# A change to a kernel

A Trainium2 kernel in Tile for eight cores. Each change is traced through the code before it is run; then its result is given, and at the end why.

## The inputs

From the reference program:

~~~python
kernel_name = 'mk_hybrid_d1_jaxref_r8_59172a'
~~~

The reference program's inputs, by name, type and shape, before any split over the cores:

~~~text
L0_attn_a_x: bfloat16 [8, 512, 128]
L0_attn_a_Wq: bfloat16 [128, 128]
L0_attn_a_bq: bfloat16 [128]
L0_attn_a_Wk: bfloat16 [128, 128]
L0_attn_a_bk: bfloat16 [128]
L0_attn_a_Wv: bfloat16 [128, 128]
L0_attn_a_bv: bfloat16 [128]
L0_attn_a_Wo: bfloat16 [128, 128]
L0_attn_a_bo: bfloat16 [128]
L0_attn_a_rel_emb: bfloat16 [32, 16]
L0_attn_b_Wq: bfloat16 [128, 128]
L0_attn_b_bq: bfloat16 [128]
L0_attn_b_Wk: bfloat16 [128, 128]
L0_attn_b_bk: bfloat16 [128]
L0_attn_b_Wv: bfloat16 [128, 128]
L0_attn_b_bv: bfloat16 [128]
L0_attn_b_Wp: bfloat16 [128, 128]
L0_attn_b_bp: bfloat16 [128]
L0_ffn_gate_w: bfloat16 [128, 8]
L0_ffn_gate_b: bfloat16 [8]
L0_ffn_w1: bfloat16 [8, 128, 512]
L0_ffn_b1: bfloat16 [8, 512]
L0_ffn_w2: bfloat16 [8, 512, 128]
L0_ffn_b2: bfloat16 [8, 128]
L0_ffn_ws1: bfloat16 [128, 512]
L0_ffn_bs1: bfloat16 [512]
L0_ffn_ws2: bfloat16 [512, 128]
L0_ffn_bs2: bfloat16 [128]
~~~

## The kernel

This version passes the check below.

~~~python
import math
import ml_dtypes
import numpy as np
from concourse import bass, mybir
AF = mybir.ActivationFunctionType
ALU = mybir.AluOpType
AX = mybir.AxisListType
F32 = mybir.dt.float32
BF16 = mybir.dt.bfloat16
P = 128
NB = 4
H = 16
EPS = 1e-5
MASK = -30000.0
SHIFT = 70.0
SCALE = 8 ** (-0.5)
def input_shard_spec():
    return {"L0_attn_a_x": (("core_a", "core_b", "hbm"), None, None)}
def _consts():
    bf = ml_dtypes.bfloat16
    ident = np.eye(P, dtype=np.float32)
    e = np.zeros((P, 512), np.float32)
    for g in range(4):
        for j in range(4):
            for dd in range(8):
                e[(4 * g + j) * 8 + dd, g * 128 + j * 32 + 1 + dd] = 1.0
                e[(4 * g + j) * 8 + dd, g * 128 + j * 32 + 9 + dd] = -1.0
    r = np.arange(P)
    maskr = np.where(r[:, None] + r[None, :] >= 127, 0.0, MASK)
    hm = (r[:, None] // 32 == np.arange(4)[None, :]).astype(np.float32)
    rows = np.stack([r % 32 == 17, r % 32 == 0], axis=1).astype(np.float32)
    c1 = np.concatenate([ident, e, ident[:, ::-1], maskr, -ident, -2 * ident, hm, rows], axis=1).astype(bf)
    n = np.arange(384) - 127
    npos = np.maximum(n, 0)
    large = 16 + (
        np.log(np.maximum(npos, 1).astype(np.float32) / np.float32(16))
        / np.float32(math.log(8.0))
        * np.float32(16)
    ).astype(np.int32)
    large = np.minimum(large, 31)
    bucket = np.where(npos < 16, npos, large)
    oh = np.zeros((32, 768 + 512), np.float32)
    oh[bucket, np.arange(384)] += 1.0
    oh[31, 0:384] -= 1.0
    oh[0:16, 384:768] = np.broadcast_to(np.where(n >= 0, 0.0, MASK), (16, 384))
    for g in range(4):
        for j in range(4):
            oh[4 * g + j, 768 + g * 128 + 32 * j + 17] = 1.0
    return c1, oh.astype(bf)
def kernel(tc, ins, outs):
    nc = tc.nc
    out = outs[0]
    I = {k.replace("L0_", ""): v for k, v in ins.items()}
    c1_np, oh_np = _consts()
    c1_d = nc.inline_tensor(c1_np, name="c1_const")
    oh_d = nc.inline_tensor(oh_np, name="oh_const")
    fd = nc.dram_tensor("bias_scratch", [16, 384], BF16)
    from contextlib import ExitStack
    with ExitStack() as st:
        cp = st.enter_context(tc.sbuf_pool(name="cpool", bufs=1))
        wk = st.enter_context(tc.sbuf_pool(name="wk", bufs=3))
        xp = st.enter_context(tc.sbuf_pool(name="xp", bufs=5))
        ptp = st.enter_context(tc.sbuf_pool(name="ptp", bufs=2))
        big = st.enter_context(tc.psum_pool(name="big", bufs=2))
        fpool = st.enter_context(tc.psum_pool(name="fpool", bufs=2))
        bpool = st.enter_context(tc.psum_pool(name="bpool", bufs=2))
        def fr():
            return fpool.tile([P, 512], F32, tag="fr", name="fr")
        def bk():
            return bpool.tile([P, 512], F32, tag="bk", name="bk")
        x_sb = cp.tile([P, NB, P], BF16, name="x_sb")
        nc.sync.dma_start(out=x_sb[:], in_=I["attn_a_x"][:, :, :].rearrange("o (b p) d -> p (o b) d", p=P))
        rel = cp.tile([32, 16], BF16, name="rel")
        nc.sync.dma_start(out=rel[:], in_=I["attn_a_rel_emb"][:, :])
        oh = cp.tile([32, 1280], BF16, name="oh")
        nc.sync.dma_start(out=oh[:], in_=oh_d[:, :])
        c1 = cp.tile([P, 1158], BF16, name="c1")
        nc.sync.dma_start(out=c1[:], in_=c1_d[:, :])
        ident = c1[:, 0:P]
        flip = c1[:, 640:768]
        maskr = c1[:, 768:896]
        nid1 = c1[:, 896:1024]
        nid2 = c1[:, 1024:1152]
        hm = c1[:, 1152:1156]
        row17 = c1[:, 1156:1157]
        row0 = c1[:, 1157:1158]
        wa = cp.tile([P, 4, P], BF16, name="wa")
        bqc = cp.tile([P, 2], BF16, name="bqc")
        nc.sync.dma_start(out=wa[:, 1, :], in_=I["attn_a_Wk"][:, :])
        nc.sync.dma_start(out=wa[:, 0, :], in_=I["attn_a_Wq"][:, :])
        nc.sync.dma_start(out=wa[:, 2, :], in_=I["attn_a_Wv"][:, :])
        nc.sync.dma_start(out=bqc[:, 0:1], in_=I["attn_a_bq"][:].unsqueeze(1))
        bvc = cp.tile([P, 2], BF16, name="bvc")
        bo = cp.tile([1, 2, P], BF16, name="bo")
        nhalf = cp.tile([P, 1], F32, name="nhalf")
        nc.gpsimd.memset(nhalf[:], -0.5)
        ones = cp.tile([1, P], BF16, name="ones")
        nc.vector.memset(ones[:], 1.0)
        junk = cp.tile([1, 8], F32, name="junk")
        nc.vector.memset(junk[:], 0.0)
        nc.scalar.activation(out=junk[:], in_=junk[:], func=AF.Exp)
        zero = cp.tile([P, 1], BF16, name="zero")
        nc.vector.memset(zero[:], 0.0)
        qbd = [cp.tile([P, 4, 4, P], BF16, name=f"qbd{i}") for i in range(NB)]
        for i in (2, 3):
            nc.scalar.copy(out=qbd[i][:].rearrange("p g j q -> p (g j q)"), in_=zero[:].to_broadcast([P, 2048]))
        ps = bk()
        nc.tensor.matmul(ps[0:16, 0:384], rel[:], oh[:, 0:384], start=True, stop=True)
        fe = cp.tile([16, 384], BF16, name="fe")
        nc.vector.scalar_tensor_tensor(
            out=fe[:], in0=ps[0:16, 0:384], scalar=2.0 * SCALE, in1=oh[0:16, 384:768], op0=ALU.mult, op1=ALU.add
        )
        nc.sync.dma_start(out=fd[:, :], in_=fe[:])
        tb = cp.tile([P, H, 2, P], BF16, name="tb")
        base = fd[:, :]
        for hh in range(2):
            src = bass.AP(base.tensor, hh * 8 * 384, [[1, P], [384, 8], [1, 2 * P]])
            nc.sync.dma_start(out=tb[:, 8 * hh : 8 * hh + 8, :, :].rearrange("p h t q -> p h (t q)"), in_=src)
        nc.sync.dma_start(out=wa[:, 3, :], in_=I["attn_a_Wo"][:, :])
        bmx = cp.tile([16, 1], F32, name="bmx")
        nc.vector.reduce_max(out=bmx[:], in_=ps[0:16, 0:384], axis=AX.X)
        cvec = cp.tile([16, 1], BF16, name="cvec")
        nc.vector.tensor_scalar(
            out=cvec[:], in0=bmx[:], scalar1=2.0 * SCALE, scalar2=-2.0 * SHIFT, op0=ALU.mult, op1=ALU.add
        )
        kb_ = cp.tile([P, 2, 4], F32, name="kb_")
        qbias = cp.tile([P, 2, 2, 4], F32, name="qbias")
        ps = bk()
        for g in range(4):
            nc.tensor.matmul(ps[:, g : g + 1], oh[0:16, 768 + g * P : 768 + g * P + P], cvec[:], start=True, stop=True)
        nc.vector.tensor_tensor(out=kb_[:, 0, :], in0=ps[:, 0:4], in1=row0.to_broadcast([P, 4]), op=ALU.add)
        def q_bias(l):
            ps = bk()
            for g in range(4):
                nc.tensor.matmul(ps[:, g : g + 1], c1[:, P + g * P : 2 * P + g * P], bqc[:, l : l + 1], start=True, stop=True)
            nc.vector.tensor_copy(out=qbias[:, l, 1, :], in_=ps[:, 0:4])
            nc.vector.tensor_tensor(out=qbias[:, l, 0, :], in0=ps[:, 0:4], in1=row17.to_broadcast([P, 4]), op=ALU.add)
        wqk = cp.tile([P, 2, 2, 512], BF16, name="wqk")
        wv = cp.tile([P, 2, P], BF16, name="wv")
        wo = cp.tile([P, 2, P], BF16, name="wo")
        for i in (1, 0):
            ps = fr()
            nc.tensor.matmul(ps[:], wa[:, i, :], c1[:, P:640], start=True, stop=True)
            nc.scalar.copy(out=wqk[:, 0, i, :], in_=ps[:])
        ps = fr()
        nc.tensor.matmul(ps[:, 0:P], wa[:, 2, :], ident, start=True, stop=True)
        nc.scalar.copy(out=wv[:, 0, :], in_=ps[:, 0:P])
        q_bias(0)
        vaug = []
        for l in range(2):
            row = []
            for b in range(NB):
                v = cp.tile([P, H, 9], BF16, name=f"vaug{l}{b}")
                nc.vector.memset(v[:, :, 8:9], 1.0)
                row.append(v)
            vaug.append(row)
        kbd = []
        for l in range(2):
            t = cp.tile([P, 4, 4, NB], BF16, name=f"kbd{l}")
            nc.vector.memset(t[:], 0.0)
            kbd.append(t)
        bm = []
        for i in range(2):
            t = cp.tile([P, 4, P], BF16, name=f"bm{i}")
            nc.vector.memset(t[:], 0.0)
            bm.append(t)
        nc.gpsimd.memset(qbd[0][:], 0.0)
        nc.vector.memset(qbd[1][:], 0.0)
        chk = cp.tile([P, 2, NB, H], F32, name="chk")
        w1 = cp.tile([P, 9, 512], BF16, name="w1")
        w1b = cp.tile([P, 9, 512], BF16, name="w1b")
        gw = cp.tile([P, 2, 8], BF16, name="gw")
        w2 = cp.tile([P, 9, 4, P], BF16, name="w2")
        b2 = cp.tile([P, P], BF16, name="b2")
        wb = cp.tile([P, 4, P], BF16, name="wb")
        w1a = cp.tile([P, 9, 512], BF16, name="w1a")
        gf = cp.tile([P, 8], F32, name="gf")
        gh = cp.tile([P, 8], BF16, name="gh")
        gl = cp.tile([P, 8], BF16, name="gl")
        bvf = cp.tile([P, 2], F32, name="bvf")
        xnm, cpad = [], []
        def later_loads():
            nc.sync.dma_start(out=bvc[:, 0:1], in_=I["attn_a_bv"][:].unsqueeze(1))
            nc.sync.dma_start(out=bo[:, 0, :], in_=I["attn_a_bo"][:].unsqueeze(0))
            nc.sync.dma_start(out=bvc[:, 1:2], in_=I["attn_b_bv"][:].unsqueeze(1))
            nc.sync.dma_start(out=bo[:, 1, :], in_=I["attn_b_bp"][:].unsqueeze(0))
            nc.sync.dma_start(out=bqc[:, 1:2], in_=I["attn_b_bq"][:].unsqueeze(1))
            nc.vector.tensor_copy(out=bvf[:], in_=bvc[:])
            ps = bk()
            nc.tensor.matmul(ps[:, 0:P], wa[:, 3, :], ident, start=True, stop=True)
            nc.vector.tensor_copy(out=wo[:, 0, :], in_=ps[:, 0:P])
            nc.sync.dma_start(out=w1[:, 8, :], in_=I["ffn_ws1"][:, :])
            nc.sync.dma_start(out=w1b[:, 8, :], in_=I["ffn_ws1"][127, :].partition_broadcast(P))
            nc.sync.dma_start(out=w1[:, 0:8, :], in_=I["ffn_w1"][:, :, :].rearrange("e d h -> d e h"))
            nc.sync.dma_start(out=w1b[:, 0:8, :], in_=I["ffn_w1"][:, 127, :].partition_broadcast(P))
            nc.sync.dma_start(out=gw[:, 0, :], in_=I["ffn_gate_w"][:, :])
            nc.sync.dma_start(out=gw[:, 1, :], in_=I["ffn_gate_w"][127, :].partition_broadcast(P))
            nc.sync.dma_start(out=w2[:, 8, :, :], in_=I["ffn_ws2"][:, :].rearrange("(p c) d -> p c d", c=4))
            nc.sync.dma_start(out=w2[:, 0:8, :, :], in_=I["ffn_w2"][:, :, :].rearrange("e (p c) d -> p e c d", c=4))
            nc.gpsimd.memset(b2[:], 0.0)
            nc.sync.dma_start(out=b2[0:8, :], in_=I["ffn_b2"][:, :])
            nc.sync.dma_start(out=b2[8:9, :], in_=I["ffn_bs2"][:].unsqueeze(0))
            for i, w in enumerate(["Wq", "Wk", "Wv", "Wp"]):
                nc.sync.dma_start(out=wb[:, i, :], in_=I["attn_b_" + w][:, :])
            for b in range(NB):
                t = cp.tile([P, P], BF16, name=f"xnm{b}")
                nc.gpsimd.memset(t[:, 127:128], 1.0)
                xnm.append(t)
            for b in range(NB):
                t = cp.tile([P, P], BF16, name=f"cpad{b}")
                nc.gpsimd.memset(t[:], 0.0)
                nc.gpsimd.memset(t[:, 8:9], 1.0)
                cpad.append(t)
        def expert_weights():
            for e in [8, 0, 1, 2, 3, 4, 5, 6, 7]:
                nc.vector.tensor_tensor(out=w1a[:, e, :], in0=w1[:, e, :], in1=w1b[:, e, :], op=ALU.subtract)
            nc.sync.dma_start(out=w1a[127:128, 0:8, :], in_=I["ffn_b1"][:, :].unsqueeze(0))
            nc.sync.dma_start(out=w1a[127:128, 8, :], in_=I["ffn_bs1"][:].unsqueeze(0))
            nc.gpsimd.tensor_tensor(out=gf[:], in0=gw[:, 0, :], in1=gw[:, 1, :], op=ALU.subtract)
            nc.gpsimd.tensor_copy(out=gh[:], in_=gf[:])
            nc.gpsimd.tensor_tensor(out=gl[:], in0=gf[:], in1=gh[:], op=ALU.subtract)
            nc.sync.dma_start(out=gh[127:128, :], in_=I["ffn_gate_b"][:].unsqueeze(0))
        def layer_b_weights():
            nc.gpsimd.memset(wqk[:, 1, :, :], 0.0)
            for i in range(2):
                dst = wqk[:, 1, i, :].rearrange("p (h c) -> p h c", c=32)
                src = wb[:, i, :].rearrange("p (h c) -> p h c", c=8)
                nc.gpsimd.tensor_copy(out=dst[:, :, 1:9], in_=src)
                nc.gpsimd.tensor_scalar(out=dst[:, :, 9:17], in0=src, scalar1=-1.0, scalar2=None, op0=ALU.mult)
            nc.gpsimd.tensor_copy(out=wv[:, 1, :], in_=wb[:, 2, :])
            nc.gpsimd.tensor_copy(out=wo[:, 1, :], in_=wb[:, 3, :])
            q_bias(1)
            nc.vector.tensor_copy(out=kb_[:, 1, :], in_=row0.to_broadcast([P, 4]))
            nc.vector.scalar_tensor_tensor(
                out=kb_[:, 1, :], in0=row17.to_broadcast([P, 4]), scalar=-2.0 * SHIFT, in1=kb_[:, 1, :], op0=ALU.mult, op1=ALU.add
            )
        def layernorm(x_ap, out_ap, width):
            stt = wk.tile([P, 6], F32, tag="stt", name="stt")
            nc.vector.bn_stats(out=stt[:], in_=x_ap)
            mv = wk.tile([P, 2], F32, tag="mv", name="mv")
            nc.vector.bn_aggr(out=mv[:], in_=stt[:])
            ve = wk.tile([P, 1], F32, tag="ve", name="ve")
            nc.vector.tensor_scalar(out=ve[:], in0=mv[:, 1:2], scalar1=EPS, scalar2=None, op0=ALU.add)
            rs = wk.tile([P, 1], F32, tag="rs", name="rs")
            ins = nc.gpsimd.tensor_tensor(out=rs[:], in0=ve[:], in1=nhalf[:, 0:1], op=ALU.pow)
            nc.vector.tensor_scalar(
                out=out_ap, in0=x_ap[:, 0:width], scalar1=mv[:, 0:1], scalar2=rs[:], op0=ALU.subtract, op1=ALU.mult
            )
            return ins
        def transpose_to(dst, src, pool, tag, perm=None, add=None, act=False):
            pt = pool.tile([P, P], BF16, tag=tag, name="tp")
            nc.tensor.transpose(pt[:], src, ident if perm is None else perm)
            if act:
                nc.scalar.copy(out=dst, in_=pt[:])
            elif add is None:
                nc.vector.tensor_copy(out=dst, in_=pt[:])
            else:
                nc.vector.tensor_scalar(out=dst, in0=pt[:], scalar1=add, scalar2=None, op0=ALU.add)
        class Attention:
            def __init__(self, l, xs, xouts, exact):
                self.l, self.xs, self.xouts, self.exact = l, xs, xouts, exact
                self.xn, self.xnT, self.kT, self.qT, self.qp, self.qd, self.pts = {}, {}, {}, {}, {}, {}, {}
            def is_exact(self, qb):
                return self.exact or (self.l == 0 and qb == 0)
            def ln(self, qb):
                self.xn[qb] = xp.tile([P, P], BF16, tag="xn", name="xn")
                return layernorm(self.xs[qb], self.xn[qb][:], P)
            def kv(self, qb, act=False):
                l = self.l
                xnT = self.xnT[qb] = xp.tile([P, P], BF16, tag="xnT", name="xnT")
                transpose_to(xnT[:], self.xn[qb][:], fpool, "fr", flip, act=act)
            def kv2(self, qb, act=False):
                l, xnT = self.l, self.xnT[qb]
                ps = fr()
                for g in range(4):
                    nc.tensor.matmul(ps[:, g * P : (g + 1) * P], wqk[:, l, 1, g * P : (g + 1) * P], xnT[:], start=True, stop=True)
                kT = self.kT[qb] = cp.tile([P, 4, P], BF16, name=f"kT{qb}", tag=f"kT{l}{qb}")
                nc.vector.tensor_tensor(
                    out=kT[:],
                    in0=ps[:].rearrange("p (g q) -> p g q", g=4),
                    in1=kb_[:, l, :].unsqueeze(2).to_broadcast([P, 4, P]),
                    op=ALU.add,
                )
                ps2 = fr()
                nc.tensor.matmul(ps2[:, 0:P], xnT[:], wv[:, l, :], start=True, stop=True)
                (nc.scalar.copy if act else nc.vector.tensor_copy)(
                    out=vaug[l][qb][:, :, 0:8], in_=ps2[:, 0:P].rearrange("p (h c) -> p h c", c=8)
                )
                if not self.exact:
                    ks = wk.tile([P, 4, 1], BF16, tag="ks", name="ks")
                    nc.vector.reduce_max(out=ks[:], in_=kT[:], axis=AX.X)
                    nc.vector.tensor_tensor(
                        out=kbd[l][:, :, :, qb : qb + 1],
                        in0=ks[:].unsqueeze(2).to_broadcast([P, 4, 4, 1]),
                        in1=hm.unsqueeze(1).unsqueeze(3).to_broadcast([P, 4, 4, 1]),
                        op=ALU.mult,
                    )
            def by_head(self, qb, qT):
                qd = self.qd[qb]
                done = []
                for j in range(4):
                    rows = slice(32 * j, 32 * j + 32)
                    eng = nc.vector if j < 2 else nc.gpsimd
                    done.append(eng.tensor_copy(out=qd[rows, :, j, :], in_=qT[rows, :, :]))
                return done[1], done[3]
            def q(self, qb):
                l, nk, exact = self.l, qb + 1, self.is_exact(qb)
                xnT = self.xnT[qb]
                pq = fr()
                for g in range(4):
                    nc.tensor.matmul(
                        pq[:, g * P : (g + 1) * P], wqk[:, l, 0, g * P : (g + 1) * P], xnT[:, ::-1], start=True, stop=True
                    )
                qT = self.qT[qb] = wk.tile([P, 4, P], BF16, tag="qT", name="qT")
                nc.vector.tensor_tensor(
                    out=qT[:],
                    in0=pq[:].rearrange("p (g q) -> p g q", g=4),
                    in1=qbias[:, l, 1 if exact else 0, :].unsqueeze(2).to_broadcast([P, 4, P]),
                    op=ALU.add,
                )
                if not exact:
                    qp = self.qp[qb] = wk.tile([P, 4, P], BF16, tag="qp", name="qp")
                    nc.vector.tensor_scalar(out=qp[:], in0=qT[:], scalar1=0.0, scalar2=None, op0=ALU.max)
            def q2(self, qb):
                l, nk, exact, qT = self.l, qb + 1, self.is_exact(qb), self.qT[qb]
                qd = self.qd[qb] = qbd[qb]
                bmt = bm[qb % 2]
                bmv = bmt[:].rearrange("p g (j c) -> p g j c", c=32)
                if exact:
                    self.by_head(qb, qT)
                    um = wk.tile([P, 4, 4, NB], BF16, tag="um", name="um")
                    for g in range(4):
                        for kb in range(nk):
                            bp = bk()
                            adds = self.band(g, kb, qb, True)
                            if adds is not None:
                                nc.tensor.matmul(bp[:], ident, adds, start=True, stop=False)
                            for j in range(4):
                                nc.tensor.matmul(
                                    bp[:, j * P : (j + 1) * P],
                                    qd[:, g, j, :],
                                    self.kT[kb][:, g, :],
                                    start=adds is None,
                                    stop=adds is None or j == 3,
                                )
                            nc.vector.reduce_max(
                                out=um[:, g, :, kb : kb + 1], in_=bp[:].rearrange("p (j k) -> p j k", j=4), axis=AX.X
                            )
                    nc.vector.reduce_max(out=bmv[:, :, :, 0:1], in_=um[:, :, :, 0:nk], axis=AX.X)
                else:
                    qp = self.qp[qb]
                    pb = fr()
                    pbv = pb[:, 0:64].rearrange("p (g j s) -> p g j s", g=4, j=4)
                    for g in range(4):
                        nc.tensor.matmul(pb[:, g * 16 : g * 16 + 16], qp[:, g, :], kbd[l][:, g, :, :], start=True, stop=True)
                    nc.vector.reduce_max(out=bmv[:, :, :, 0:1], in_=pbv[:, :, :, 0:nk], axis=AX.X)
            def q3(self, qb):
                exact, qT, bmt = self.is_exact(qb), self.qT[qb], bm[qb % 2]
                pn = fr()
                for g in range(4):
                    nc.tensor.matmul(pn[:, g * P : (g + 1) * P], bmt[:, g, :], nid1 if exact else nid2, start=True, stop=True)
                nc.vector.tensor_tensor(out=qT[:], in0=pn[:].rearrange("p (g q) -> p g q", g=4), in1=qT[:], op=ALU.add)
                return self.by_head(qb, qT)
            def fronts(self, *qbs):
                for step in (self.ln, self.kv, self.kv2, self.q, self.q2, self.q3):
                    for qb in qbs:
                        step(qb)
            def pairs(self, qb):
                us = [(g, kb) for g in range(4) for kb in range(qb + 1)]
                return [us[i : i + 2] for i in range(0, len(us), 2)]
            def band(self, g, kb, qb, adds):
                if self.l == 0:
                    return tb[:, 4 * g : 4 * g + 4, qb - kb, :] if kb >= qb - 1 else None
                return maskr.unsqueeze(1).to_broadcast([P, 4, P]) if adds and kb == qb else None
            def score(self, qb):
                l = self.l
                qd = self.qd[qb]
                self.pts[qb] = {}
                for i, units in enumerate(self.pairs(qb)):
                    bp = big.tile([P, 2, 512], F32, tag="big", name="st")
                    for u, (g, kb) in enumerate(units):
                        adds = self.band(g, kb, qb, self.exact)
                        if adds is not None:
                            nc.tensor.matmul(bp[:, u, :], ident, adds, start=True, stop=False)
                        nc.tensor.matmul(bp[:, u, :], self.kT[kb][:, g, :], qd[:, g, :, :], start=adds is None, stop=True)
                    pt = ptp.tile([P, 2, 4, P], BF16, tag=f"pt{i}", name=f"pt{i}")
                    nc.scalar.activation(
                        out=pt[:].rearrange("p u j q -> p u (j q)"), in_=bp[:], func=AF.Exp, scale=0.5 if l == 0 else 0.5 * SCALE
                    )
                    for u, (g, kb) in enumerate(units):
                        self.pts[qb][(g, kb)] = pt[:, u, :, :]
                        if l == 1 and not self.exact and kb == qb:
                            nc.gpsimd.affine_select(
                                out=pt[:, u, :, :],
                                in_=pt[:, u, :, :],
                                pattern=[[0, 4], [1, P]],
                                compare_op=ALU.is_ge,
                                fill=0.0,
                                base=-127,
                                channel_multiplier=1,
                            )
            def back(self, qb):
                l, nk = self.l, qb + 1
                po = bk()
                for g in range(4):
                    for j in range(4):
                        h = 4 * g + j
                        for kb in range(nk):
                            nc.tensor.matmul(
                                po[:, h * 9 : h * 9 + 9],
                                self.pts[qb][(g, kb)][:, j, :],
                                vaug[l][kb][:, h, :],
                                start=kb == 0,
                                stop=kb == qb,
                            )
                pov = po[:, 0:144].rearrange("p (h c) -> p h c", c=9)
                sums = chk[:, l, qb, :].unsqueeze(2)
                nc.vector.tensor_scalar(out=sums, in0=pov[:, :, 8:9], scalar1=1e-30, scalar2=None, op0=ALU.max)
                rc = wk.tile([P, H, 1], F32, tag="rc", name="rc")
                nc.vector.reciprocal(out=rc[:], in_=sums)
                ao = wk.tile([P, P], BF16, tag="ao", name="ao")
                nc.vector.tensor_tensor(
                    out=ao[:].rearrange("p (h c) -> p h c", c=8), in0=pov[:, :, 0:8], in1=rc[:].to_broadcast([P, H, 8]), op=ALU.mult
                )
                aoT = wk.tile([P, P], BF16, tag="aoT", name="aoT")
                transpose_to(aoT[:], ao[:], bpool, "bk", add=bvf[:, l : l + 1])
                py = bk()
                nc.tensor.matmul(py[:, 0:P], ones, bo[:, l, :], start=True, stop=False)
                nc.tensor.matmul(py[:, 0:P], aoT[:], wo[:, l, :], start=False, stop=True)
                nc.vector.tensor_tensor(out=self.xouts[qb], in0=py[:, 0:P], in1=self.xs[qb], op=ALU.add)
        class Moe:
            def __init__(self, hf, xs, xouts):
                self.hf, self.xs, self.xouts = hf, xs, xouts
            def front(self):
                hf = self.hf
                self.xnT = xnT = wk.tile([P, 256], BF16, tag="xnTm", name="xnTm")
                self.cs, self.cT, self.route = [], [], []
                for bb in range(2):
                    b = 2 * hf + bb
                    layernorm(self.xs[b], xnm[b][:, 0:127], 127)
                    transpose_to(xnT[:, bb * P : (bb + 1) * P], xnm[b][:], fpool, "fr")
                    pl = fr()
                    nc.tensor.matmul(pl[:, 0:8], xnT[:, bb * P : (bb + 1) * P], gh[:], start=True, stop=False)
                    nc.tensor.matmul(pl[:, 0:8], xnT[:, bb * P : (bb + 1) * P], gl[:], start=False, stop=True)
                    lg = wk.tile([P, 8], F32, tag=f"lg{bb}", name="lg")
                    nc.vector.tensor_copy(out=lg[:], in_=pl[:, 0:8])
                    mx = wk.tile([P, 8], F32, tag=f"mx{bb}", name="mx")
                    nc.vector.max(out=mx[:], in_=lg[:])
                    d = wk.tile([P, 1], F32, tag=f"d{bb}", name="d")
                    nc.vector.tensor_tensor(out=d[:], in0=mx[:, 0:1], in1=mx[:, 1:2], op=ALU.subtract)
                    self.route.append((lg, mx, d))
                self.accs = [None, None]
                self.todo = []
            def gates(self):
                for bb in range(2):
                    b = 2 * self.hf + bb
                    lg, mx, d = self.route[bb]
                    th = wk.tile([P, 1], F32, tag="th", name="th")
                    nc.scalar.activation(out=th[:], in_=d[:], func=AF.Tanh, scale=0.5)
                    wl = wk.tile([P, 1], F32, tag="wl", name="wl")
                    nc.gpsimd.tensor_scalar(out=wl[:], in0=th[:], scalar1=-0.5, scalar2=0.5, op0=ALU.mult, op1=ALU.add)
                    a = wk.tile([P, 8], F32, tag="a", name="a")
                    nc.vector.tensor_scalar(out=a[:], in0=lg[:], scalar1=mx[:, 0:1], scalar2=th[:], op0=ALU.is_ge, op1=ALU.mult)
                    gm = wk.tile([P, 8], F32, tag="gm", name="gm")
                    nc.vector.tensor_scalar(out=gm[:], in0=lg[:], scalar1=mx[:, 1:2], scalar2=None, op0=ALU.is_ge)
                    c = wk.tile([P, 8], F32, tag=f"c{bb}", name=f"c{bb}")
                    nc.vector.scalar_tensor_tensor(out=c[:], in0=a[:], scalar=wl[:], in1=gm[:], op0=ALU.add, op1=ALU.mult)
                    self.cs.append(c)
                    nc.vector.tensor_copy(out=cpad[b][:, 0:8], in_=c[:])
                    cT = wk.tile([P, P], BF16, tag=f"cT{bb}", name=f"cT{bb}")
                    transpose_to(cT[:], cpad[b][:], fpool, "fr")
                    self.cT.append(cT)
            def experts(self, es):
                for e in es:
                    hp = big.tile([P, 4, 256], F32, tag="big", name="hp")
                    for ch in range(4):
                        nc.tensor.matmul(hp[:, ch, :], w1a[:, e, ch::4], self.xnT[:], start=True, stop=True)
                    hs = wk.tile([P, 4, 256], BF16, tag="hs", name="hs")
                    nc.scalar.activation(out=hs[:], in_=hp[:], func=AF.Gelu)
                    if e == 8:
                        self.gates()
                    self.todo.append((e, hs))
                    if len(self.todo) > 1:
                        self.second()
                    if e == 7:
                        self.second()
            def second(self):
                e, hs = self.todo.pop(0)
                for bb in range(2):
                    b = 2 * self.hf + bb
                    py = bk()
                    for ch in range(4):
                        nc.tensor.matmul(
                            py[:, 0:P], hs[:, ch, bb * P : (bb + 1) * P], w2[:, e, ch, :], start=ch == 0, stop=(ch == 3 and e != 8)
                        )
                    acc = None
                    if e == 8:
                        nc.tensor.matmul(py[:, 0:P], self.cT[bb][:], b2[:], start=False, stop=True)
                        acc = wk.tile([P, P], F32, tag=f"acc{bb}", name=f"acc{bb}")
                        nc.vector.tensor_tensor(out=acc[:], in0=py[:, 0:P], in1=self.xs[b], op=ALU.add)
                    else:
                        if e == 7:
                            dst = self.xouts[b]
                        else:
                            acc = wk.tile([P, P], F32, tag=f"acc{bb}", name=f"acc{bb}")
                            dst = acc[:]
                        nc.vector.scalar_tensor_tensor(
                            out=dst, in0=py[:, 0:P], scalar=self.cs[bb][:, e : e + 1], in1=self.accs[bb][:], op0=ALU.mult, op1=ALU.add
                        )
                    self.accs[bb] = acc
        xs0 = [x_sb[:, b, :] for b in range(NB)]
        def blocks(name):
            ts = [cp.tile([P, P], F32, name=f"{name}{b}") for b in range(NB)]
            return [t[:] for t in ts]
        x1, x2, x3 = blocks("x1_"), blocks("x2_"), blocks("x3_")
        mine = cp.tile([P, NB, P], BF16, name="mine")
        every = cp.tile([P, 8, NB * P], BF16, name="every")
        xo = [mine[:, b, :] for b in range(NB)]
        def body(exact, first):
            A = Attention(0, xs0, x1, exact)
            M0, M1 = Moe(0, x1, x2), Moe(1, x1, x2)
            B = Attention(1, x2, x3, exact)
            N0, N1 = Moe(0, x3, xo), Moe(1, x3, xo)
            rest = [1, 2, 3, 4, 5, 6, 7]
            for qb in range(NB):
                pw = A.ln(qb)
            A.kv(0, True)
            A.kv(1, True)
            A.kv2(0, True)
            A.kv2(1, True)
            A.q(1)
            A.kv(2)
            A.q2(1)
            A.kv2(2)
            A.q3(1)
            A.q(2)
            A.kv(3)
            A.q2(2)
            A.kv2(3)
            A.q3(2)
            A.q(0)
            A.q2(0)
            A.q(3)
            A.q3(0)
            A.q2(3)
            dv, pl = A.q3(3)
            if first:
                with tc.issue_after(pw.ins):
                    later_loads()
            A.score(1)
            A.score(2)
            A.score(0)
            A.back(1)
            A.back(2)
            A.back(0)
            if first:
                with tc.issue_after(dv.ins), tc.issue_after(pl.ins):
                    expert_weights()
                    layer_b_weights()
            M0.front()
            A.score(3)
            A.back(3)
            M0.experts([8, 0])
            M1.front()
            M0.experts(rest)
            M1.experts([8, 0])
            B.fronts(0, 1)
            M1.experts(rest)
            B.fronts(2, 3)
            B.score(0)
            B.score(1)
            B.back(0)
            B.score(2)
            B.back(1)
            N0.front()
            B.score(3)
            B.back(2)
            B.back(3)
            N0.experts([8, 0])
            N1.front()
            N0.experts(rest)
            N1.experts([8, 0] + rest)
        with tc.manual_schedule(engines={mybir.EngineType.Activation, mybir.EngineType.SP}):
            body(False, True)
        with tc.collective(replica_groups=[list(range(8))], shared_outs=[every[:]], sems=1) as cc:
            (recv,) = cc.sems
            inc = cc.remote_dma_broadcast_einops(
                every[:], mine[:].rearrange("p b d -> p (b d)"), remote_sem=recv, repeat="R p f -> S p R f"
            )
            cc.wait_inc(recv, inc, acquire=[every[:]])
        nc.sync.dma_start(
            out=out[:, :, :].rearrange("r (b p) d -> p r b d", p=P),
            in_=every[:].rearrange("p r (b d) -> p r b d", b=NB),
        )
~~~

## The check

Each version is built for the chip and then run in the instruction-level simulator with its race detector on. The run must end, and the outputs must be finite and agree with the reference within bounds. A version can fail by a data race, a semaphore race, a deadlock, NaN or inf, wrong values, a read of memory that it has not written, or a refusal by the build. The simulator fills memory that was never written with NaN and refuses most reads of bytes that still belong to an earlier tile. Tile gives a tile its slot at its first write; tiles of one tag take their slots in the order in which the code first writes them, while other ready work may be reordered; a deadlock over slots is found when the kernel is built.

## Change 1, to the kernel above

~~~diff
--- before.py
+++ after.py
@@ -213,7 +213,7 @@
                 cpad.append(t)
         def expert_weights():
             for e in [8, 0, 1, 2, 3, 4, 5, 6, 7]:
-                nc.vector.tensor_tensor(out=w1a[:, e, :], in0=w1[:, e, :], in1=w1b[:, e, :], op=ALU.subtract)
+                nc.gpsimd.tensor_tensor(out=w1a[:, e, :], in0=w1[:, e, :], in1=w1b[:, e, :], op=ALU.subtract)
             nc.sync.dma_start(out=w1a[127:128, 0:8, :], in_=I["ffn_b1"][:, :].unsqueeze(0))
             nc.sync.dma_start(out=w1a[127:128, 8, :], in_=I["ffn_bs1"][:].unsqueeze(0))
             nc.gpsimd.tensor_tensor(out=gf[:], in0=gw[:, 0, :], in1=gw[:, 1, :], op=ALU.subtract)
@@ -239,11 +239,9 @@
             nc.vector.bn_stats(out=stt[:], in_=x_ap)
             mv = wk.tile([P, 2], F32, tag="mv", name="mv")
             nc.vector.bn_aggr(out=mv[:], in_=stt[:])
-            ve = wk.tile([P, 1], F32, tag="ve", name="ve")
-            nc.vector.tensor_scalar(out=ve[:], in0=mv[:, 1:2], scalar1=EPS, scalar2=None, op0=ALU.add)
             rs = wk.tile([P, 1], F32, tag="rs", name="rs")
-            ins = nc.gpsimd.tensor_tensor(out=rs[:], in0=ve[:], in1=nhalf[:, 0:1], op=ALU.pow)
-            nc.vector.tensor_scalar(
+            nc.gpsimd.scalar_tensor_tensor(out=rs[:], in0=mv[:, 1:2], scalar=EPS, in1=nhalf[:], op0=ALU.add, op1=ALU.pow)
+            ins = nc.gpsimd.tensor_scalar(
                 out=out_ap, in0=x_ap[:, 0:width], scalar1=mv[:, 0:1], scalar2=rs[:], op0=ALU.subtract, op1=ALU.mult
             )
             return ins
@@ -288,7 +286,7 @@
                 )
                 if not self.exact:
                     ks = wk.tile([P, 4, 1], BF16, tag="ks", name="ks")
-                    nc.vector.reduce_max(out=ks[:], in_=kT[:], axis=AX.X)
+                    nc.gpsimd.tensor_reduce(out=ks[:], in_=kT[:], op=ALU.max, axis=AX.X)
                     nc.vector.tensor_tensor(
                         out=kbd[l][:, :, :, qb : qb + 1],
                         in0=ks[:].unsqueeze(2).to_broadcast([P, 4, 4, 1]),
@@ -563,9 +561,25 @@
             M0.experts([8, 0])
             M1.front()
             M0.experts(rest)
-            M1.experts([8, 0])
-            B.fronts(0, 1)
-            M1.experts(rest)
+            M1.experts([8, 0, 1])
+            B.ln(0)
+            B.ln(1)
+            M1.experts([2])
+            B.kv(0)
+            B.kv2(0)
+            M1.experts([3])
+            B.kv(1)
+            B.q(0)
+            M1.experts([4])
+            B.kv2(1)
+            B.q2(0)
+            M1.experts([5])
+            B.q3(0)
+            M1.experts([6])
+            B.q(1)
+            B.q2(1)
+            M1.experts([7])
+            B.q3(1)
             B.fronts(2, 3)
             B.score(0)
             B.score(1)
~~~

### Trace

1. The hunks, in order.
 - `expert_weights`: nine subtractions into `w1a[:, e, :]` move from `nc.vector` to `nc.gpsimd`. Each is `[128, 512]` bf16 in SBUF.
 - `layernorm`: tile and tag `ve` go. `rs` comes from one `gpsimd.scalar_tensor_tensor` (add EPS, then pow with `nhalf[:]`). The normalising `tensor_scalar` moves to gpsimd and becomes the returned `ins`. Tags touched: `stt`, `mv`, `rs`.
 - `kv2`: `ks` (`[P, 4, 1]` bf16) comes from `gpsimd.tensor_reduce` with max over X of `kT` (`[P, 4, 128]`).
 - `body`: `M1.experts([8, 0])`, `B.fronts(0, 1)`, `M1.experts(rest)` become an interleaving. Tags: `fr`, `bk`, `big`, `hs`, `xn`, `xnT`, `qT`, `qp`, `ks`, and `bm[0]`, `bm[1]`.

2. `expert_weights`, operands. `w1`, `w1b` and `w1a` all come from `cp`, an SBUF pool, so no GpSimd operand lies in PSUM. Each output is the difference of two bf16 values rounded to bf16, as before. The same function already does `nc.gpsimd.tensor_tensor(out=gf[:], ... op=ALU.subtract)`.

3. Can the bias rows be overwritten? Subtractions write all 128 partitions of `w1a[:, e, :]`; afterwards `dma_start(out=w1a[127:128, 0:8, :]...)` writes row 127. The write-after-write is between a tile's traced accesses, so Tile places the wait, now against Pool instead of Vector. `w1a[:, e, ch::4]` is read by `experts`, after both in the code. Closed.

4. Does `issue_after` make a cycle? The block is under `tc.issue_after(dv.ins), tc.issue_after(pl.ins)`. `pl` is `done[3]`, a gpsimd copy in `A.q3(3)`. The subtractions now hang on `pl` rather than `dv`; their other inputs are the loads traced in `later_loads`. That block's gpsimd instructions hang on `pw.ins`, the gpsimd instruction that `A.ln(3)` returns; the one it returned before was also on gpsimd. `A.ln(3)` needs only `x_sb` and `nhalf`. All edges point forward.

5. `layernorm`, numbers. Before: `ve = var + EPS`, `rs = ve ** -0.5`. After: `(mv[:, 1:2] + EPS) ** nhalf`, with `op0` combining `in0` and the scalar and `op1` bringing in `in1`. That is `(in0 op0 scalar) op1 in1`, the order used by `fe` and by `c`. Shapes are `[P,1]`, `[P,1]`, `[P,1]`, all F32 in SBUF. `nhalf` was written by `nc.gpsimd.memset(nhalf[:], -0.5)` before any call. The value is the same.

6. Is each new instruction legal on gpsimd? Pow on gpsimd is already used by the removed `tensor_tensor`, and `gpsimd.tensor_scalar` exists in `gates`. The pointer scalars `mv[:, 0:1]` and `rs[:]` share F32. Inputs are `x_sb` (bf16) or `x1`, `x2`, `x3` (F32), and outputs are `xn` or `xnm[b][:, 0:127]` (bf16), all SBUF. For `scalar_tensor_tensor` on gpsimd the Trainium skill does not say yes or no. This stays as a residual risk, with no printed line against it.

7. Ordering inside the new layernorm. `mv` is written by Vector `bn_aggr` and read twice on Pool; `rs` is written on Pool and read by the next Pool instruction. The Trainium skill's GPSIMD Engine Reference says consecutive Pool instructions do not form a barrier between cores. Here partition p of `rs` is written and read by the core that owns p, and Tile also tracks the tile's read after write. No stale value can arise.

8. `ks`: does the reduction keep its meaning? The vector form reduced axis X of `[P, 4, 128]` into `[P, 4, 1]`; the new form has the same output and axis, with `op=ALU.max`. Max selects an existing bf16 value, so no low-precision sum is involved. `kT` is SBUF, written by Vector from `ps`. The skill's GPSIMD page measures a partition-axis `tensor_reduce`, and gives VectorE as the choice for the free axis as a matter of engine selection. It states no prohibition. This is the second residual build risk.

9. `M1` by hand. `experts([8, 0, 1])`: `gates()` runs, 8 is appended; 0 is appended, `second()` does 8; 1 is appended, `second()` does 0. `todo` holds 1. `experts([2])` does 1, and so on; `experts([7])` does 6, then `if e == 7` does 7. This matches the former sequence of expert sums. `hs` has three slots and at most two entries wait, so it does not fill.

10. Is every B input ready? `B.ln(0)` and `B.ln(1)` read `x2[0]` and `x2[1]`, written by `M0.second()` for e = 7 within `M0.experts(rest)`, earlier in the code. `B.fronts(2, 3)` reads `x2[2]`, `x2[3]`, written by `M1.experts([7])`, placed before it.

11. Per-block chain. Block 0: ln, kv, kv2, q, q2, q3. Block 1: ln, kv, kv2, q, q2, q3. `q(0)` sets `qT[0]` and `qp[0]` (layer 1 is non-exact), and `q2(0)` reads `qp[0]`. `q2(0)` reads all of `kbd[1][:, g, :, :]`; columns not yet set were zeroed by the memset, and `pbv[:, :, :, 0:nk]` keeps only column 0. `q2(0)` fills `bm[0]`, used by `q3(0)`; `q2(1)` fills `bm[1]`. `fronts(2, 3)` reuses them only later, with Tile's waits.

12. Could slots lock? In `fr` (two slots), each tile's evacuation depends on nothing that needs a later `fr` tile: `pq` to `qT`, `pb` to `bm`, `pn` to `qT`. `kv2` writes its first `ps`, then `ps2`, each emptied by itself. `M1.second` uses `bk` and B's fronts do not. `qT` and `qp` have three slots, and A's tiles finish before. `xn` and `xnT` have five; B's second waits for one of A's, whose readers are all earlier. `mv` is now released by the Pool `tensor_scalar`, which in `ln` needs its inputs and an `xn` slot. No cycle appears.

13. The manually ordered engines. Activation sees M1's Gelus (and Tanh in `gates`) because `B.kv(0)` and `B.kv2` use `act=False`. Every Gelu depends on `w1a` and `xnT` of M1, not on B. SP's order changes nowhere. Then `B.score(0)` follows `q3(0)`, as it needs.

14. Weighing. Values are unchanged, the reorder preserves every producer before its reader, and new cross-engine edges fall to Tile. The riskiest new accesses are the gpsimd `scalar_tensor_tensor` and free-axis `tensor_reduce`. Their operands are all SBUF, from `cp` and `wk`, which closes the PSUM rule; engine support alone stays open. The forecast is a pass, with a build refusal as the chief alternative.

Verdict before the run: it passes the check (chance of passing: 77 in 100).

### Result

The version was refused by the build.

~~~text
ValueError: I-246: Engine Pool is invalid for TensorScalarPtr instruction. Must be DVE. A scalar_tensor_tensor runs only on the Vector engine (DVE), and the compiler refuses the program. Use nc.vector.scalar_tensor_tensor
~~~

## Trying a fix

Step 6 left this risk open. I-246 names Pool, TensorScalarPtr and `scalar_tensor_tensor`: the only such gpsimd call writes `rs` in `layernorm`. Splitting the add and pow into forms Pool accepts keeps both there.

~~~diff
--- before.py
+++ after.py
@@ -241,5 +241,7 @@
             nc.vector.bn_aggr(out=mv[:], in_=stt[:])
             rs = wk.tile([P, 1], F32, tag="rs", name="rs")
-            nc.gpsimd.scalar_tensor_tensor(out=rs[:], in0=mv[:, 1:2], scalar=EPS, in1=nhalf[:], op0=ALU.add, op1=ALU.pow)
+            ve = wk.tile([P, 1], F32, tag="ve", name="ve")
+            nc.gpsimd.tensor_scalar(out=ve[:], in0=mv[:, 1:2], scalar1=EPS, scalar2=None, op0=ALU.add)
+            nc.gpsimd.tensor_tensor(out=rs[:], in0=ve[:], in1=nhalf[:, 0:1], op=ALU.pow)
             ins = nc.gpsimd.tensor_scalar(
                 out=out_ap, in0=x_ap[:, 0:width], scalar1=mv[:, 0:1], scalar2=rs[:], op0=ALU.subtract, op1=ALU.mult
~~~

The pow is the call of the passing version, and `gates` already runs an immediate `gpsimd.tensor_scalar`, so the refused form is gone. Tag `ve` returns at its former size. Two forms may have been hidden behind the first refusal: the gpsimd `tensor_scalar` with pointer scalars, and the free-axis `gpsimd.tensor_reduce` into `ks`. The second is the larger risk, and it keeps the chance moderate. Chance of passing: 57 in 100.

The patched version was refused by the build.

~~~text
AssertionError: assertion failed: (engine == EngineType::DVE &&
matches!(axis, AxisListType::X | AxisListType::XY | AxisListType::XYZ |
AxisListType::XYZW)) ||
(engine == EngineType::Pool &&
matches!(axis, AxisListType::C | AxisListType::XYZWC))
~~~

### A second try, on top of the first

The first fault is gone; the build now stops at one it hid. The assertion admits a reduction on DVE over X, XY, XYZ or XYZW, and on Pool only over C or XYZWC. It names no line, but the one reduction issued on Pool is `nc.gpsimd.tensor_reduce(out=ks[:], in_=kT[:], op=ALU.max, axis=AX.X)` in `kv2`, reached for the first time by `A.kv2(0, True)`, since layer 0 is not exact. The change moved it there from Vector. `ks` needs one maximum per partition and group over the 128 keys, so axis C would mix partitions and give other values. The repair must keep X, which leaves DVE: that line itself is the fault and returns to `nc.vector.reduce_max`. The remaining reductions are already on Vector, and the other moves stay on Pool.

~~~diff
--- before.py
+++ after.py
@@ -289,5 +289,5 @@
                 if not self.exact:
                     ks = wk.tile([P, 4, 1], BF16, tag="ks", name="ks")
-                    nc.gpsimd.tensor_reduce(out=ks[:], in_=kT[:], op=ALU.max, axis=AX.X)
+                    nc.vector.reduce_max(out=ks[:], in_=kT[:], axis=AX.X)
                     nc.vector.tensor_tensor(
                         out=kbd[l][:, :, :, qb : qb + 1],
~~~

The restored line is the passing version's, so engine and axis agree and `ks` keeps its values. Since `A.ln` is traced before `A.kv2`, the gpsimd `tensor_scalar` with pointer scalars got through tracing, though later build stages have not judged it. The interleaved `M1` and `B` steps have not run either; their slots and producers were followed in steps 9 to 13. Those two unseen parts are the remaining risk, and a pass is likelier. Chance of passing: 84 in 100.

The patched version passed the check.

The run confirms that the build accepts both mends and that the interleaved version agrees with the reference; the patched version was not run on a chip. The patch cures both faults for the check. The EPS add, the power and the normalising stay on Pool, as do the nine subtractions. The move of the `ks` maximum is given up, and so is the fusion of the EPS add and the power into one instruction. The `ve` tile, which the change had removed, is back.

## Why change 1 failed

Engine legality belongs to the instruction form: by the first message a `scalar_tensor_tensor` is for Vector alone, whatever its ALU operations and operand memory. A reduction is bound by engine and axis together, by the second message: the free axis goes with Vector. Before the change, `layernorm` used `tensor_scalar` on Vector and `tensor_tensor` on gpsimd, and `kv2` used `nc.vector.reduce_max`, so both rules were kept.

On a chip. The build refuses this version, so no program exists and nothing reaches a chip.

The trace in hindsight. Step 6 reached the first line and let it through: "This stays as a residual risk". What it cited in favour, pow in `tensor_tensor` and the `gpsimd.tensor_scalar` in `gates`, concerns other instruction forms. Step 5 had cited `fe` and `c` for the operand order without noting that both are on `nc.vector`.

The printed code gave a warning, though no proof: the starting kernel uses gpsimd for `tensor_tensor`, `tensor_scalar`, `tensor_copy`, `memset` and `affine_select`, but keeps every `scalar_tensor_tensor` and every reduction on Vector. Step 14 named a build refusal as the chief alternative and both instructions as the riskiest, so the places were found and the weight was wrong.

Step 8 left `gpsimd.tensor_reduce` open in the same way, and the first try's run settled it: the build refuses it along the free axis. The Trainium skill's GPSIMD Engine Reference, which the step cited, gives the free-axis reduction to VectorE and the partition-axis one to GPSIMD. The step read that as a matter of engine selection; it was also the line that the build draws.

To carry over. When a change moves work to gpsimd or fuses two operations there, check the instruction form itself against its engine, not only the ALU operation and the operand memory. A `scalar_tensor_tensor` must be on Vector, and so must a `tensor_reduce` along the free axes alone.
